# A change to a kernel

A Trainium2 kernel in raw Bass. Each change is traced through the code before it is run; then its result is given, and at the end why.

## The inputs

From the reference program:

~~~python
kernel_name = 'mk_flamingo_gated_d1_seqx_r4_3967c9'
~~~

The reference program's inputs, by name, type and shape:

~~~text
x: float32 [4, 1024, 256]
ctx_1024: float32 [4, 77, 256]
mask_B_ik0: int32 [4]
g_xattn: float32 [1]
g_ffn: float32 [1]
L0_xattn_Wq: float32 [256, 256]
L0_xattn_Wk: float32 [256, 256]
L0_xattn_Wv: float32 [256, 256]
L0_xattn_Wo: float32 [256, 256]
L0_ffn_W1: float32 [1024, 256]
L0_ffn_b1: float32 [1024]
L0_ffn_W2: float32 [256, 1024]
L0_ffn_b2: float32 [256]
~~~

## The kernel

This version passes the check below. Parts that the changes do not touch are left out, as marked.

~~~python
from contextlib import ExitStack
import concourse.bass as bass
from concourse import mybir
F32 = mybir.dt.float32
F32R = mybir.dt.float32r
BF16 = mybir.dt.bfloat16
F16 = mybir.dt.float16
ALU = mybir.AluOpType
ACT = mybir.ActivationFunctionType
AX_X = mybir.AxisListType.X
P = 128
HEADS = 16
EPS = 1e-5
def gated_cross_attention_block(nc, x, ctx, g_xattn, g_ffn, Wq, Wk, Wv, Wo, W1, b1, W2, b2, out):
    B, S, D = x.shape
    NK = ctx.shape[1]
    FF = W1.shape[0]
    DH = D // HEADS
    KT = D // P
    HH = P // DH
    FT = FF // P
    BLK = 512
    NB = B * S // BLK
    BPB = S // BLK
    SUB = BLK // P
    HK = HH * NK
    TH = -(-HK // P)
    NT = KT * TH
    ROWS = [min(P, HK - t * P) for t in range(TH)]
    VH = DH + 1
    HEADS_OF = [(t * P // NK, (t * P + ROWS[t] - 1) // NK + 1) for t in range(TH)]
    NMX = SUB * KT * 2
    MAX_AFTER = [[0, 0, 2], [2, 2, 2], [2, 2, 2], [1, 1, 0]]
    assert sum(map(sum, MAX_AFTER)) == NMX and FT == 2 * SUB
    assert BPB == 2 and NB >= 4 and HK % 2 == 0 and NT % 2 == 0 and FT % 2 == 0
    x_v = x.rearrange("b t d -> (b t) d").rearrange("(n p s) d -> n p (s d)", p=P, s=SUB)
    out_v = out.rearrange("b t d -> (b t) d").rearrange("(n p s) d -> n p (s d)", p=P, s=SUB)
    with ExitStack() as stack:
        def sb(name, shape, dt=F32):
            return stack.enter_context(nc.sbuf_tensor(name, shape, dt))
        def psum(name):
            return stack.enter_context(nc.psum_tensor(name, [P, 512], F32))
        def sem(name):
            return stack.enter_context(nc.semaphore(name))
        ring = [psum("ring0"), psum("ring1")]
        turn = [psum("turn0"), psum("turn1")]
# ... lines 47 to 64 left out
        W1T = sb("W1T", [P, KT, FF], F32R)
        W2T = sb("W2T", [P, FT, D], F32R)
        b1_r = sb("b1_r", [FT, P])
        b1_s = sb("b1_s", [P, FT])
        b2_s = sb("b2_s", [P, D])
        b2_g = sb("b2_g", [P, D])
        gates = sb("gates", [P, 2])
        tg = sb("tg", [P, 2])
        wabs = sb("wabs", [P, 2, FT])
        wsum = sb("wsum", [P, 2])
        wscale = sb("wscale", [P, 2])
        thr = sb("thr", [P, 2, 2])
        ctx_s = sb("ctx_s", [NK, D])
        ctxT = sb("ctxT", [P, KT, NK])
        K_f = sb("K_f", [P, KT, HK])
        K_hi, K_lo = sb("K_hi", [P, KT, HK], F32R), sb("K_lo", [P, KT, HK], F32R)
        Vn = sb("Vn", [NK, 2, D], F16)
        V_s = sb("V_s", [P, TH, 2, KT, HH, VH], F16)
        xb = [sb(f"xb{i}", [P, SUB, D]) for i in range(2)]
        xr = sb("xr", [P, SUB, D])
        stats = [sb(f"stats{i}", [P, SUB, 6]) for i in range(2)]
        lnp = [sb(f"lnp{i}", [P, 6, SUB]) for i in range(2)]
        rstd = [sb(f"rstd{i}", [P, SUB]) for i in range(2)]
        shift = [sb(f"shift{i}", [P, SUB]) for i in range(2)]
        xn = [sb(f"xn{i}", [P, SUB, D]) for i in range(2)]
        xT_hi, xT_lo = sb("xT_hi", [P, KT, BLK], F32R), sb("xT_lo", [P, KT, BLK], F32R)
        qT_hi, qT_lo = sb("qT_hi", [P, KT, BLK], F32R), sb("qT_lo", [P, KT, BLK], F32R)
        nm = sb("nm", [P, SUB, HEADS])
        nmb = sb("nmb", [P, SUB, 2 * HEADS], BF16)
        nmT = sb("nmT", [2 * HEADS, BLK], BF16)
        PR = NT // 2
        probs = sb("probs", [P, PR, BLK])
        p_hi, p_lo = sb("p_hi", [P, NT, BLK], F16), sb("p_lo", [P, NT, BLK], F16)
        rz = [sb(f"rz{i}", [P, HEADS]) for i in range(2)]
        o_s = sb("o_s", [P, SUB, D])
        oT_hi, oT_lo = xT_hi, xT_lo
        x2 = sb("x2", [P, SUB, D])
        x2T_hi, x2T_lo = sb("x2T_hi", [P, KT, BLK], F32R), sb("x2T_lo", [P, KT, BLK], F32R)
        h_f = sb("h_f", [P, FT, BLK])
        w12 = h_f[:, :, :].rearrange("p f n -> p (f n)")
        W1_s = w12[:, 0:FT * D].rearrange("p (f n) -> p f n", n=D)
        W2_s = w12[:, FT * D:].rearrange("p (k n) -> p k n", n=FF)
        h_hi, h_lo = sb("h_hi", [P, FT, BLK], F32R), sb("h_lo", [P, FT, BLK], F32R)
        y = [sb(f"y{i}", [P, SUB, D]) for i in range(2)]
        tneg = y[1][:, :, :].rearrange("p s d -> p (s d)")
        in_x = [sem(f"in_x{i}") for i in range(2)]
        in_r = sem("in_r")
        in_ctx = sem("in_ctx")
        in_wq, in_wk, in_wv, in_wo = sem("in_wq"), sem("in_wk"), sem("in_wv"), sem("in_wo")
        in_w1, in_w2, in_b1, in_b2, in_g = sem("in_w1"), sem("in_w2"), sem("in_b1"), sem("in_b2"), sem("in_g")
        pool_chain = sem("pool_chain")
        ones_set = sem("ones_set")
        tg_set, b2_set = sem("tg_set"), sem("b2_set")
        wq_hi_set, wq_lo_set, wo_hi_set, wo_lo_set = (sem(f"{w}_set") for w in ("wq_hi", "wq_lo", "wo_hi", "wo_lo"))
        wabs_set, wsum_done, thr_step = sem("wabs_set"), sem("wsum_done"), sem("thr_step")
        tneg_set, tern_set = sem("tneg_set"), sem("tern_set")
        wt_done, wt_set = sem("wt_done"), sem("wt_set")
        ctxT_done, ctxT_set, kT_done, k_masked, k_hi_set, k_lo_set = (
            sem(s) for s in ("ctxT_done", "ctxT_set", "kT_done", "k_masked", "k_hi_set", "k_lo_set"))
        vn_done, vn_hi_set, vn_set = sem("vn_done"), sem("vn_hi_set"), sem("vn_set")
        v_done, v_set, v_ones_set = sem("v_done"), sem("v_set"), sem("v_ones_set")
        st_set, half_set, mean_set, sq_set, var_set, ve_set, rstd_set, shift_set, xn_set = (
            [sem(f"{s}{i}") for i in range(2)]
            for s in ("st_set", "half_set", "mean_set", "sq_set", "var_set", "ve_set", "rstd_set", "shift_set", "xn_set"))
        xT_done, xT_hi_set, xT_lo_set = sem("xT_done"), sem("xT_hi_set"), sem("xT_lo_set")
        q_done, q_hi_set, q_lo_set = sem("q_done"), sem("q_hi_set"), sem("q_lo_set")
        mx_done, mx_red, nm_hi_set, nm_set = sem("mx_done"), sem("mx_red"), sem("nm_hi_set"), sem("nm_set")
        nmT_done, nmT_set = sem("nmT_done"), sem("nmT_set")
        s_done, exp_done, p_hi_set, p_lo_set, pv_done, rz_set, o_set = (
            sem(s) for s in ("s_done", "exp_done", "p_hi_set", "p_lo_set", "pv_done", "rz_set", "o_set"))
        oT_done, oT_hi_set, oT_lo_set = sem("oT_done"), sem("oT_hi_set"), sem("oT_lo_set")
        wo_done, x2_set, y_base = sem("wo_done"), sem("x2_set"), sem("y_base")
        x2T_done, x2T_hi_set, x2T_lo_set = sem("x2T_done"), sem("x2T_hi_set"), sem("x2T_lo_set")
        f1_done, gelu_done, h_hi_set, h_lo_set, f2_done, y_set = (
            sem(s) for s in ("f1_done", "gelu_done", "h_hi_set", "h_lo_set", "f2_done", "y_set"))
        y_free = [sem(f"y_free{i}") for i in range(2)]
        N_CONST = 15
        def steps(eng, step):
            step(-1, 1, True, False, False, None, 0)
            step(0, 0, True, True, False, 0, None)
            with eng.Fori(0, (NB - 2) // 2) as i:
                step(2 * i + 1, 1, True, True, True, i, i + 1)
                step(2 * i + 2, 0, True, True, True, i + 1, None)
            step(NB - 1, 1, False, True, True, NB // BPB - 1, None)
            step(NB, 0, False, False, True, None, None)
        block = stack.enter_context(nc.Block())
        @block.sync
        def _(sp):
            sp.dma_start(xb[0][:, :, :], x_v[0].rearrange("p (s d) -> p s d", s=SUB)).then_inc(in_x[0], 16)
            sp.dma_start(ctx_s[:, :], ctx[0]).then_inc(in_ctx, 16)
            for w, w_s, w_in in ((Wq, Wq_s, in_wq), (Wk, Wk_s, in_wk), (Wv, Wv_s, in_wv), (Wo, Wo_s, in_wo)):
                sp.dma_start(w_s[:, :, :], w.rearrange("(k p) n -> p k n", p=P)).then_inc(w_in, 16)
            sp.dma_start(gates[:, 0:1], g_xattn.partition_broadcast(P)).then_inc(in_g, 16)
            sp.dma_start(gates[:, 1:2], g_ffn.partition_broadcast(P)).then_inc(in_g, 16)
            sp.dma_start(b2_s[:, :], b2.partition_broadcast(P)).then_inc(in_b2, 16)
            sp.dma_start(b1_r[:, :], b1.rearrange("(f p) -> f p", p=P)).then_inc(in_b1, 16)
            sp.dma_start(xb[1][:, :, :], x_v[1].rearrange("p (s d) -> p s d", s=SUB)).then_inc(in_x[1], 16)
            sp.dma_start(W1_s[:, :, :], W1.rearrange("(f p) n -> p f n", p=P)).then_inc(in_w1, 16)
            sp.dma_start(W2_s[:, :, :], W2.rearrange("(k p) n -> p k n", p=P)).then_inc(in_w2, 16)
            def step(n, par, a, b, c, own, batch):
                first, second = not b and not c, b and not c
                prep_v = b and par == 0
                if b and a and c:
                    sp.wait_ge(xn_set[0], SUB * n)
                    sp.dma_start(xb[1 - par][:, :, :], x_v[n + 1].rearrange("p (s d) -> p s d", s=SUB)
                                 ).then_inc(in_x[1 - par], 16)
                if b and batch is not None:
                    sp.wait_ge(ctxT_done, batch)
                    sp.dma_start(ctx_s[:, :], ctx[batch]).then_inc(in_ctx, 16)
                if b and c:
                    sp.wait_ge(x2_set, SUB * n)
                if b:
                    sp.dma_start(xr[:, :, :], x_v[n].rearrange("p (s d) -> p s d", s=SUB)).then_inc(in_r, 16)
            steps(sp, step)
            for par in range(2):
                sp.wait_ge(y_free[par], 16 * (NB // 2 + 1))
        @block.gpsimd
        def _(pool):
            done = [0]
            def chain(ins):
                done[0] += 1
                ins.then_inc(pool_chain, 1)
                return done[0]
            def band(t, pattern, width):
                pool.wait_ge(pool_chain, chain(nc.gpsimd.affine_select(
                    out=t, in_=t, pattern=[[-s, c] for s, c in pattern], compare_op=ALU.is_ge, fill=0.0,
                    base=0, channel_multiplier=1)))
                return chain(nc.gpsimd.affine_select(
                    out=t, in_=t, pattern=pattern, compare_op=ALU.is_ge, fill=0.0,
                    base=width - 1, channel_multiplier=-1))
            def diagonal(t, pattern, base):
                return chain(nc.gpsimd.affine_select(
                    out=t, in_=t, pattern=pattern, compare_op=ALU.not_equal, fill=1.0,
                    base=base, channel_multiplier=-1))
# ... lines 199 to 204 left out
            band(kmask[:, :], [[DH, HH]], DH)
            def inverse_deviation(which, blk):
                pool.wait_ge(ve_set[which], blk + 1)
                nc.gpsimd.tensor_tensor(rstd[which][:, :], lnp[which][:, 5, :], neg_half[:, :], ALU.pow
                                        ).then_inc(rstd_set[which], 1)
                pool.wait_ge(mean_set[which], blk + 1)
                pool.wait_ge(rstd_set[which], blk + 1)
                nc.gpsimd.tensor_tensor(shift[which][:, :], lnp[which][:, 3, :], rstd[which][:, :], ALU.mult
                                        ).then_inc(shift_set[which], 1)
            def prepare():
                pool.wait_ge(in_wq, 16)
                pool.wait_ge(wq_hi_set, 1)
                nc.gpsimd.tensor_tensor(Wq_lo[:, :, :], Wq_s[:, :, :], Wq_hi[:, :, :].bitcast(F32), ALU.subtract
                                        ).then_inc(wq_lo_set, 1)
                pool.wait_ge(pool_chain, chain(nc.gpsimd.memset(vmask[:, :, :], 1.0)))
# ... lines 220 to 234 left out
                pool.wait_ge(wo_hi_set, 1)
                nc.gpsimd.tensor_tensor(Wo_lo[:, :, :], Wo_s[:, :, :], Wo_hi[:, :, :].bitcast(F32), ALU.subtract
                                        ).then_inc(wo_lo_set, 1)
                pool.wait_ge(in_b2, 16)
                pool.wait_ge(tg_set, 1)
                nc.gpsimd.tensor_scalar(b2_g[:, :], b2_s[:, :], tg[:, 1:2], None, ALU.mult).then_inc(b2_set, 1)
            def step(n, par, a, b, c, own, batch):
                first, second = not b and not c, b and not c
                prep_v = b and par == 0
                if first:
                    pool.wait_ge(pool_chain, 3)
                    inverse_deviation(0, n + 1)
                if first:
                    prepare()
                if b:
                    for t in range(NT):
                        pool.wait_ge(p_hi_set, NT * n + t + 1)
                        rows = ROWS[t % TH]
                        nc.gpsimd.tensor_tensor(p_lo[:rows, t, :], probs[:rows, t % PR, :], p_hi[:rows, t, :], ALU.subtract
                                                ).then_inc(p_lo_set, 1)
                        if t == 0 and a:
                            inverse_deviation(0, n + 1)
                if c:
                    for f in range(FT - 1):
                        pool.wait_ge(h_hi_set, FT * (n - 1) + f + 1)
                        nc.gpsimd.tensor_tensor(h_lo[:, f, :], h_f[:, f, :], h_hi[:, f, :].bitcast(F32), ALU.subtract
                                                ).then_inc(h_lo_set, 1)
                if b:
                    inverse_deviation(1, n)
                    if second:
                        pool.wait_ge(b2_set, 1)
                    if c:
                        pool.wait_ge(y_free[par], 16 * (own + 1))
                    nc.gpsimd.tensor_tensor(y[par][:, :, :], x2[:, :, :],
                                            b2_g[:, :].unsqueeze(1).broadcast_to([P, SUB, D]), ALU.add
                                            ).then_inc(y_base, 1)
            steps(pool, step)
        @block.scalar
        def _(act):
            def copy(dst, src, done):
                nc.scalar.activation(dst, src, ACT.Copy).then_inc(done, 1)
            def normalize(which, blk, src, transposed):
                act.wait_ge(shift_set[which], blk + 1)
                if transposed:
                    act.wait_ge(transposed, KT * blk)
                for s in range(SUB):
                    nc.scalar.activation(xn[which][:, s, :], src[:, s, :], ACT.Identity, bias=shift[which][:, s:s + 1],
                                         scale=rstd[which][:, s:s + 1]).then_inc(xn_set[which], 1)
            act.wait_ge(in_wq, 16)
            copy(Wq_hi[:, :, :], Wq_s[:, :, :], wq_hi_set)
            act.wait_ge(in_g, 32)
            nc.scalar.activation(tg[:, :], gates[:, :], ACT.Tanh).then_inc(tg_set, 1)
            def step(n, par, a, b, c, own, batch):
                first, second = not b and not c, b and not c
                prep_v = b and par == 0
                def scores(t0, t1):
                    for t in range(t0, t1):
                        rows = ROWS[t % TH]
                        act.wait_ge(s_done, NT * n + t + 1)
                        if c or t >= PR:
                            act.wait_ge(p_lo_set, NT * n + t - PR + 1)
                        nc.scalar.activation(probs[:rows, t % PR, :], ring[t % 2][:rows, :], ACT.Exp
                                             ).then_inc(exp_done, 1)
                def high_part(dst, bank, blk, done, hi_set, h):
                    act.wait_ge(done, KT * blk + h + 1)
                    copy(dst[:, h, :], bank[h][:, :], hi_set)
                def gelu(f):
                    act.wait_ge(f1_done, FT * (n - 1) + f + 1)
                    nc.scalar.activation(h_f[:, f, :], ring[f % 2][:, :], ACT.Gelu, bias=b1_s[:, f:f + 1]
                                         ).then_inc(gelu_done, 1)
                if b:
                    scores(0, 2)
                if c:
                    high_part(x2T_hi, mxb, n - 1, x2T_done, x2T_hi_set, 0)
                if b:
                    scores(2, 3)
                if c:
                    high_part(x2T_hi, mxb, n - 1, x2T_done, x2T_hi_set, 1)
                if b:
                    scores(3, 4)
                if a:
                    normalize(0, n + 1, xb[1 - par], None if first else xT_done)
                if b:
                    scores(4, 6)
                if a:
                    if c:
                        act.wait_ge(wo_done, SUB * n)
                    high_part(xT_hi, turn, n + 1, xT_done, xT_hi_set, 0)
                if b:
                    scores(6, 7)
                if a:
                    high_part(xT_hi, turn, n + 1, xT_done, xT_hi_set, 1)
                if b:
                    scores(7, NT)
                if a:
                    for h in range(KT):
                        if b and h == 0:
                            act.wait_ge(mx_done, NMX * (n + 1))
                        high_part(qT_hi, turn, n + 1, q_done, q_hi_set, h)
                if first:
                    act.wait_ge(in_wo, 16)
                    copy(Wo_hi[:, :, :], Wo_s[:, :, :], wo_hi_set)
                if c:
                    for f in range(FT):
                        gelu(f)
                if b:
                    if a:
                        act.wait_ge(q_done, KT * (n + 2))
                    for h in range(KT):
                        high_part(oT_hi, turn, n, oT_done, oT_hi_set, h)
                    normalize(1, n, x2, x2T_done if c else None)
                if c:
                    act.wait_ge(y_set, SUB * n)
                    act.dma_start(out_v[n - 1].rearrange("p (s d) -> p s d", s=SUB), y[1 - par][:, :, :]
                                  ).then_inc(y_free[1 - par], 16)
                if second:
                    for g in range(4 * KT):
                        act.wait_ge(wt_done, g + 1)
                        dst = W1T[:, g // 2 % KT, g % 2 * 512:g % 2 * 512 + 512] if g < 2 * KT else (
                            W2T[:, :, :].rearrange("p (q f) (k d) -> p k q f d", q=2, k=KT)[:, (g - 2 * KT) // 2, g % 2])
                        src = ring[g % 2][:, :]
                        if g >= 2 * KT:
                            src = src.rearrange("p (f d) -> p f d", d=P)
                        copy(dst, src, wt_set)
                    act.wait_ge(wt_done, 4 * KT + 1)
                    copy(b1_s[:, :], ring[0][:, 0:FT], wt_set)
            steps(act, step)
        @block.vector
        def _(dve):
            def statistics(which, blk, src):
                diff, total, m2, minus_mean, sq, ve = (lnp[which][:, i, :] for i in range(6))
                for s in range(SUB):
                    nc.vector.bn_stats(stats[which][:, s, :], src[:, s, :]).then_inc(st_set[which], 1)
                dve.wait_ge(st_set[which], SUB * (blk + 1))
                even, odd = stats[which][:, :, 0:3], stats[which][:, :, 3:6]
                nc.vector.tensor_tensor(diff, even[:, :, 1], odd[:, :, 1], ALU.subtract).then_inc(half_set[which], 1)
                nc.vector.tensor_tensor(total, even[:, :, 1], odd[:, :, 1], ALU.add).then_inc(half_set[which], 1)
                nc.vector.tensor_tensor(m2, even[:, :, 2], odd[:, :, 2], ALU.add).then_inc(half_set[which], 1)
                dve.wait_ge(half_set[which], 3 * (blk + 1))
                nc.vector.scalar_tensor_tensor(sq, diff, D / 4, diff, ALU.mult, ALU.mult).then_inc(sq_set[which], 1)
                nc.vector.tensor_scalar(minus_mean, total, -0.5, None, ALU.mult).then_inc(mean_set[which], 1)
                dve.wait_ge(sq_set[which], blk + 1)
                nc.vector.tensor_tensor(diff, sq, m2, ALU.add).then_inc(var_set[which], 1)
                dve.wait_ge(var_set[which], blk + 1)
                nc.vector.tensor_scalar(ve, diff, 1.0 / D, EPS, ALU.mult, ALU.add).then_inc(ve_set[which], 1)
            def low_part(dst, hi, bank, blk, hi_set, lo_set, h):
                dve.wait_ge(hi_set, KT * blk + h + 1)
                nc.vector.tensor_tensor(dst[:, h, :], bank[h][:, :], hi[:, h, :].bitcast(F32), ALU.subtract
                                        ).then_inc(lo_set, 1)
            nc.vector.memset(ones[:, :], 1.0).then_inc(ones_set, 1)
            nc.vector.memset(V_s[:, :, :, :, :, :].rearrange("p t w k h c -> p (t w k h c)"), 0.0).then_inc(v_ones_set, 1)
            def step(n, par, a, b, c, own, batch):
                first, second = not b and not c, b and not c
                prep_v = b and par == 0
                def context_T():
                    dve.wait_ge(ctxT_done, batch + 1)
                    if b:
                        dve.wait_ge(vn_done, batch)
                    nc.vector.tensor_copy(ctxT[:, :, :], mxb[0][:, 0:KT * P].rearrange("p (k c) -> p k c", k=KT)[:, :, 0:NK]
                                          ).then_inc(ctxT_set, 1)
                def keys():
                    dve.wait_ge(kT_done, batch + 1)
                    if first:
                        dve.wait_ge(pool_chain, 6)
                    for k in range(KT):
                        src = mxb[1][:, k * P:k * P + NK].unsqueeze(1).broadcast_to([P, HH, NK])
                        msk = kmask[:, :].unsqueeze(2).broadcast_to([P, HH, NK])
                        nc.vector.tensor_tensor(K_f[:, k, :].rearrange("p (h m) -> p h m", h=HH), src, msk, ALU.mult
                                                ).then_inc(k_masked, 1)
                def keys_high():
                    if b:
                        dve.wait_ge(s_done, NT * (n + 1))
                    dve.wait_ge(k_masked, KT * (batch + 1))
                    nc.vector.tensor_copy(K_hi[:, :, :], K_f[:, :, :]).then_inc(k_hi_set, 1)
                def keys_low():
                    dve.wait_ge(k_hi_set, batch + 1)
                    nc.vector.tensor_tensor(K_lo[:, :, :], K_f[:, :, :], K_hi[:, :, :].bitcast(F32), ALU.subtract
                                            ).then_inc(k_lo_set, 1)
                def values():
                    dve.wait_ge(vn_done, own + 1)
                    if c:
                        dve.wait_ge(v_done, TH * own)
                    nc.vector.tensor_copy(Vn[:, 0, :], y_ps[0:NK, 0:D]).then_inc(vn_hi_set, 1)
                    dve.wait_ge(vn_hi_set, own + 1)
                    nc.vector.tensor_tensor(Vn[:, 1, :], y_ps[0:NK, 0:D], Vn[:, 0, :], ALU.subtract
                                            ).then_inc(vn_set, 1)
                def value_rows(t0, t1):
                    for t in range(t0, t1):
                        dve.wait_ge(v_done, TH * own + t + 1)
                        if c and t == 0:
                            dve.wait_ge(pv_done, SUB * n)
                        if second and t == 0:
                            dve.wait_ge(pool_chain, N_CONST)
                            dve.wait_ge(v_ones_set, 1)
                        r = ROWS[t]
                        dst = V_s[:r, t].rearrange("p w k h c -> p (w k) h c")[:, :, :, 0:DH]
                        src = ybank[(t + 1) % 2][:r, :].rearrange("p (w h d) -> p w h d", w=2 * KT, h=HH)
                        msk = vmask[:r, t, :].unsqueeze(1).unsqueeze(3).broadcast_to([r, 2 * KT, HH, DH])
                        nc.vector.tensor_tensor(dst, src, msk, ALU.mult).then_inc(v_set, 1)
                        if second:
                            nc.vector.tensor_copy(V_s[:, t, 0, :, :, DH], vmask[:, t, :].unsqueeze(1).broadcast_to([P, KT, HH])
                                                  ).then_inc(v_ones_set, 1)
                def p_high(t):
                    rows = ROWS[t % TH]
                    dve.wait_ge(exp_done, NT * n + t + 1)
                    if t == 0 and c:
                        dve.wait_ge(pv_done, SUB * n)
                    nc.vector.tensor_copy(p_hi[:rows, t, :], probs[:rows, t % PR, :]).then_inc(p_hi_set, 1)
                def h_high(f):
                    dve.wait_ge(gelu_done, FT * (n - 1) + f + 1)
                    nc.vector.tensor_copy(h_hi[:, f, :], h_f[:, f, :]).then_inc(h_hi_set, 1)
                    if f == FT - 1:
                        dve.wait_ge(h_hi_set, FT * n)
                        nc.vector.tensor_tensor(h_lo[:, f, :], h_f[:, f, :], h_hi[:, f, :].bitcast(F32), ALU.subtract
                                                ).then_inc(h_lo_set, 1)
                def head_outputs(s):
                    dve.wait_ge(pv_done, SUB * n + s + 1)
                    o_v = o_ps[:, 0:HEADS * VH].rearrange("p (h c) -> p h c", c=VH)
                    nc.vector.reciprocal(rz[s % 2][:, :], o_v[:, :, DH]).then_inc(rz_set, 1)
                    dve.wait_ge(rz_set, SUB * n + s + 1)
                    nc.vector.tensor_tensor(
                        o_s[:, s, :].rearrange("p (h d) -> p h d", h=HEADS), o_v[:, :, 0:DH],
                        rz[s % 2][:, :].unsqueeze(2).broadcast_to([P, HEADS, DH]), ALU.mult).then_inc(o_set, 1)
                def maxima(g):
                    s, hh = divmod(g, 2 * KT)
                    dve.wait_ge(mx_done, NMX * (n + 1) + g + 1)
                    nc.vector.tensor_reduce(nm[:, s, hh * (HH // 2):(hh + 1) * (HH // 2)],
                                            mxb[g % 2][:, 0:HK // 2].rearrange("p (h m) -> p h m", m=NK), AX_X, ALU.max,
                                            negate=True).then_inc(mx_red, 1)
                def max_parts():
                    dve.wait_ge(mx_red, NMX * (n + 2))
                    nc.vector.tensor_copy(nmb[:, :, 0:HEADS], nm[:, :, :]).then_inc(nm_hi_set, 1)
                    dve.wait_ge(nm_hi_set, n + 2)
                    nc.vector.tensor_tensor(nmb[:, :, HEADS:], nm[:, :, :], nmb[:, :, 0:HEADS], ALU.subtract
                                            ).then_inc(nm_set, 1)
                def residual(s):
                    dve.wait_ge(wo_done, SUB * n + s + 1)
                    if s == 0:
                        dve.wait_ge(in_r, 16 * (n + 1))
                    if c and s == 0:
                        dve.wait_ge(xn_set[1], SUB * n)
                        dve.wait_ge(y_base, n)
                    nc.vector.scalar_tensor_tensor(x2[:, s, :], ybank[s % 2][:, 0:D], tg[:, 0:1], xr[:, s, :],
                                                   ALU.mult, ALU.add).then_inc(x2_set, 1)
                def mlp_out(s):
                    dve.wait_ge(f2_done, SUB * (n - 1) + s + 1)
                    dve.wait_ge(y_base, n)
                    yv = y[1 - par][:, s, :]
                    nc.vector.scalar_tensor_tensor(yv, ybank[s % 2][:, 0:D], tg[:, 1:2], yv, ALU.mult, ALU.add
                                                   ).then_inc(y_set, 1)
                def weight_sizes():
                    dve.wait_ge(in_w1, 16)
                    nc.vector.tensor_reduce(wabs[:, 0, :], W1_s[:, :, :], AX_X, ALU.add,
                                            apply_absolute_value=True).then_inc(wabs_set, 1)
                    dve.wait_ge(in_w2, 16)
                    nc.vector.tensor_reduce(wabs[:, 1, :], W2_s[:, :, :].rearrange("p k (c d) -> p (k c) d", d=D),
                                            AX_X, ALU.add, apply_absolute_value=True).then_inc(wabs_set, 1)
                def thresholds():
                    dve.wait_ge(wsum_done, 1)
                    nc.vector.tensor_reduce(wsum[:, :], y_ps[:, 0:2 * FT].rearrange("p (w f) -> p w f", w=2),
                                            AX_X, ALU.add).then_inc(thr_step, 1)
                    dve.wait_ge(thr_step, 1)
                    nc.vector.tensor_scalar(wscale[:, :], wsum[:, :], 1.0 / (D * FF), 1e-8, ALU.mult, ALU.max
                                            ).then_inc(thr_step, 1)
                    dve.wait_ge(thr_step, 2)
                    for i, sign in enumerate((0.5, -0.5)):
                        nc.vector.tensor_scalar(thr[:, i, :], wscale[:, :], sign, None, ALU.mult).then_inc(thr_step, 1)
                    dve.wait_ge(thr_step, 4)
                def ternary(w, w_s):
                    flat = w_s[:, :, :].rearrange("p k n -> p (k n)")
                    half = FT * D // 2
                    for i in range(2):
                        part = flat[:, i * half:(i + 1) * half]
                        if w or i:
                            dve.wait_ge(tern_set, 2 * w + i)
                        nc.vector.tensor_scalar(tneg, part, thr[:, 1, w:w + 1], None, ALU.is_lt).then_inc(tneg_set, 1)
                        dve.wait_ge(tneg_set, 2 * w + i + 1)
                        nc.vector.scalar_tensor_tensor(part, part, thr[:, 0, w:w + 1], tneg,
                                                       ALU.is_gt, ALU.subtract).then_inc(tern_set, 1)
                def split(t0, t1):
                    if b:
                        for t in range(t0, t1):
                            p_high(t)
                if a:
                    dve.wait_ge(in_x[1 - par], 16 * ((own if batch is None else batch) + 1))
                    statistics(0, n + 1, xb[1 - par])
                split(0, 2)
                if c:
                    low_part(x2T_lo, x2T_hi, mxb, n - 1, x2T_hi_set, x2T_lo_set, 0)
                if c:
                    low_part(x2T_lo, x2T_hi, mxb, n - 1, x2T_hi_set, x2T_lo_set, 1)
                split(2, 4)
                if batch is not None:
                    context_T()
                if prep_v:
                    values()
                split(4, 6)
                if a:
# ... lines 533 to 537 left out
                split(6, 7)
                if batch is not None:
                    keys()
                if prep_v:
# ... lines 542 to 549 left out
                if a:
                    for h in range(KT):
                        low_part(qT_lo, qT_hi, turn, n + 1, q_hi_set, q_lo_set, h)
                if batch is not None:
                    keys_high()
                if second:
                    thresholds()
                    ternary(0, W1_s)
                if a or b:
                    g = 0
                    for r in range(SUB):
                        for i in range(2):
                            if a:
                                for _ in range(MAX_AFTER[r][i]):
                                    maxima(g)
                                    g += 1
                            if c:
                                h_high(2 * r + i)
                        if a:
                            for _ in range(MAX_AFTER[r][2]):
                                maxima(g)
                                g += 1
                        if b:
                            head_outputs(r)
                else:
                    for f in range(FT):
                        h_high(f)
                if a:
                    max_parts()
                if batch is not None:
                    keys_low()
                if c:
                    mlp_out(0)
                if b:
                    for h in range(KT):
                        low_part(oT_lo, oT_hi, turn, n, oT_hi_set, oT_lo_set, h)
                if a:
                    dve.wait_ge(nmT_done, n + 2)
                    nc.vector.tensor_copy(nmT[:, :], mxb[0][0:2 * HEADS, 0:BLK // 2].bitcast(BF16)).then_inc(nmT_set, 1)
                if c:
                    mlp_out(1)
                if b:
                    for s in range(SUB):
                        residual(s)
                    dve.wait_ge(x2_set, SUB * (n + 1))
                    statistics(1, n, x2)
                if c:
                    mlp_out(2)
                if c:
                    mlp_out(3)
                if first:
                    weight_sizes()
                if second:
                    ternary(1, W2_s)
            steps(dve, step)
        @block.tensor
        def _(pe):
            def transposes(src, src_set, bank, blk, done):
                for h in range(KT):
                    for s in range(SUB):
                        if h == 0:
                            pe.wait_ge(src_set, SUB * blk + s + 1)
                        ins = nc.tensor.transpose(bank[h][:, s * P:(s + 1) * P], src[:, s, h * P:(h + 1) * P], ident[:, :])
                    ins.then_inc(done, 1)
            def three(out_, a_hi, a_lo, b_hi, b_lo, first, last):
                nc.tensor.matmul(out_, a_hi, b_hi, start=first, stop=False)
                nc.tensor.matmul(out_, a_lo, b_hi, start=False, stop=False)
                return nc.tensor.matmul(out_, a_hi, b_lo, start=False, stop=last)
            def step(n, par, a, b, c, own, batch):
                first, second = not b and not c, b and not c
                prep_v = b and par == 0
                def scores(t0, t1):
                    for t in range(t0, t1):
                        h, i = divmod(t, TH)
                        rows = ROWS[i]
                        if t == 0:
                            pe.wait_ge(nmT_set, n + 1)
                            pe.wait_ge(k_lo_set, own + 1)
                            pe.wait_ge(q_lo_set, KT * (n + 1))
                        if t >= 2:
                            pe.wait_ge(exp_done, NT * n + t - 1)
                        elif c and batch is not None:
                            pe.wait_ge(wt_set, 4 * KT + 1)
                        cols = slice(i * P, i * P + rows)
                        o = ring[t % 2][:rows, :]
                        nc.tensor.matmul(o, K_hi[:, h, cols], qT_hi[:, h, :], start=True, stop=False)
                        nc.tensor.matmul(o, K_hi[:, h, cols], qT_lo[:, h, :], start=False, stop=False)
                        nc.tensor.matmul(o, K_lo[:, h, cols], qT_hi[:, h, :], start=False, stop=False)
                        nc.tensor.matmul(o, headsel[:, h, cols], nmT[:, :], start=False, stop=True).then_inc(s_done, 1)
                def query():
                    pe.wait_ge(xT_lo_set, KT * (n + 2))
                    if first:
                        pe.wait_ge(wq_lo_set, 1)
                    for h in range(KT):
                        cols = slice(h * P, (h + 1) * P)
                        for k in range(KT):
                            ins = three(turn[h][:, :], Wq_hi[:, k, cols], Wq_lo[:, k, cols], xT_hi[:, k, :], xT_lo[:, k, :],
                                        k == 0, k == KT - 1)
                        ins.then_inc(q_done, 1)
                def context_T():
                    pe.wait_ge(in_ctx, 16 * (batch + 1))
                    if c:
                        pe.wait_ge(x2T_lo_set, KT * n)
                    for k in range(KT):
                        ins = nc.tensor.transpose(mxb[0][:, k * P:k * P + NK], ctx_s[:, k * P:(k + 1) * P],
                                                  ident[0:NK, 0:NK])
                    ins.then_inc(ctxT_done, 1)
                def keys():
                    pe.wait_ge(ctxT_set, batch + 1)
                    if first:
                        pe.wait_ge(in_wk, 16)
                    for h in range(KT):
                        for k in range(KT):
                            ins = nc.tensor.matmul(mxb[1][:, h * P:h * P + NK], Wk_s[:, k, h * P:(h + 1) * P],
                                                   ctxT[:, k, 0:NK], start=(k == 0), stop=(k == KT - 1))
                    ins.then_inc(kT_done, 1)
                def values():
                    if second:
                        pe.wait_ge(in_wv, 16)
                    if c:
                        pe.wait_ge(y_set, SUB * (n - 1))
                    for k in range(KT):
                        ins = nc.tensor.matmul(y_ps[0:NK, 0:D], ctxT[:, k, :], Wv_s[:, k, :],
                                               start=(k == 0), stop=(k == KT - 1))
                    ins.then_inc(vn_done, 1)
                def value_rows(t0, t1):
                    if t0 == 0:
                        pe.wait_ge(vn_set, own + 1)
                        if second:
                            pe.wait_ge(pool_chain, N_CONST)
                    for t in range(t0, t1):
                        if t >= 2:
                            pe.wait_ge(v_set, TH * own + t - 1)
                        nc.tensor.matmul(ybank[(t + 1) % 2][:ROWS[t], :], keysel[:, t * P:t * P + ROWS[t]],
                                         Vn[:, :, :].rearrange("m w d -> m (w d)"), start=True, stop=True
                                         ).then_inc(v_done, 1)
                def mlp_in(f):
                    if f == 0:
                        pe.wait_ge(x2T_lo_set, KT * n)
                    if f >= 2:
                        pe.wait_ge(gelu_done, FT * (n - 1) + f - 1)
                    elif b:
                        pe.wait_ge(exp_done, NT * n + NT - 1 + f)
# ... lines 693 to 731 left out
                def project(s):
# ... lines 733 to 739 left out
                    else:
                        pe.wait_ge(x2_set, SUB * n + s - 1)
                    cols = slice(s * P, (s + 1) * P)
                    for k in range(KT):
# ... lines 744 to 748 left out
                def mlp_out(s):
                    if s == 0:
                        pe.wait_ge(h_lo_set, FT * n)
                    elif s == 1:
                        if b:
                            pe.wait_ge(o_set, SUB * (n + 1))
                    elif b:
                        pe.wait_ge(x2_set, SUB * n + s + 1)
                    else:
                        pe.wait_ge(y_set, SUB * (n - 1) + s - 1)
                    cols = slice(s * P, (s + 1) * P)
                    for f in range(FT):
                        for part in (h_hi, h_lo):
                            ins = nc.tensor.matmul(ybank[s % 2][:, 0:D], part[:, f, cols], W2T[:, f, :],
                                                   start=(f == 0 and part is h_hi), stop=(f == FT - 1 and part is h_lo))
                    ins.then_inc(f2_done, 1)
                def ternary_T():
                    for g in range(4 * KT):
                        if g < 2:
                            pe.wait_ge(exp_done, NT)
                        else:
                            pe.wait_ge(wt_set, g - 1)
                        pe.wait_ge(tern_set, 2 if g < 2 * KT else 4)
                        for j in range(4):
                            if g < 2 * KT:
# ... lines 774 to 781 left out
                    pe.wait_ge(wt_set, 4 * KT - 1)
                    nc.tensor.transpose(ring[0][:, 0:FT], b1_r[:, :], ident[0:FT, 0:FT]).then_inc(wt_done, 1)
                def max_transposes():
                    pe.wait_ge(nm_set, n + 2)
                    if first:
                        pe.wait_ge(pool_chain, N_CONST)
                    for s in range(SUB):
                        ins = nc.tensor.transpose(mxb[0][0:2 * HEADS, s * P // 2:(s + 1) * P // 2].bitcast(BF16),
                                                  nmb[:, s, :], ident_b[:, :])
                    ins.then_inc(nmT_done, 1)
# ... lines 792 to 866 left out
_INS = ["x", "ctx_1024", "mask_B_ik0", "g_xattn", "g_ffn", "L0_xattn_Wq", "L0_xattn_Wk", "L0_xattn_Wv", "L0_xattn_Wo",
        "L0_ffn_W1", "L0_ffn_b1", "L0_ffn_W2", "L0_ffn_b2"]
def kernel(**inputs):
# ... lines 870 to 875 left out
    for name in _INS:
# ... lines 877 to 880 left out
        args.append(nc.dram_tensor(f"in_{name}_dram", a.shape, _mybir.dt.from_np(a.dtype), kind="ExternalInput").ap())
    shape = inputs["x"].shape
    args.append(nc.dram_tensor("out_dram", shape, _mybir.dt.float32, kind="ExternalOutput").ap())
# ... lines 884 to 887 left out
~~~

## The check

Each version is built for the chip and then run in the instruction-level simulator with its race detector on. The run must end, and the outputs must be finite and agree with the reference within bounds. A version can fail by a data race, a semaphore race, a deadlock, NaN or inf, wrong values, a read of memory that it has not written, or a refusal by the build. The simulator fills memory that was never written with NaN and refuses most reads of bytes that still belong to an earlier tile. The race detector takes semaphore waits and drains, with what follows from them, as order. Queue order serves between TensorE's matmuls and transposes, except in the row-tile case below; on another engine it does not order a compute instruction's write after an earlier compute instruction's read, whatever the distance. It also counts as data races, when nothing orders them, two engines on one PSUM bank and 32-partition quadrant, reads included; two matmuls from different row tiles of one tiling mode into one bank and quadrant; and two Pool instructions in which different Q7 cores both read or both write the same 16 partitions, the cores being counted from each operand's start partition. A wait on an engine's compute instruction covers its earlier compute instructions. Most reads of SBUF or PSUM bytes last written under another tensor's name are refused, padding included.

## Change 1, to the kernel above

~~~diff
--- before.py
+++ after.py
@@ -31,6 +31,7 @@
     HEADS_OF = [(t * P // NK, (t * P + ROWS[t] - 1) // NK + 1) for t in range(TH)]
     NMX = SUB * KT * 2
     MAX_AFTER = [[0, 0, 2], [2, 2, 2], [2, 2, 2], [1, 1, 0]]
+    LOW_ON_VECTOR = (2, 5, 7)
     assert sum(map(sum, MAX_AFTER)) == NMX and FT == 2 * SUB
     assert BPB == 2 and NB >= 4 and HK % 2 == 0 and NT % 2 == 0 and FT % 2 == 0
     x_v = x.rearrange("b t d -> (b t) d").rearrange("(n p s) d -> n p (s d)", p=P, s=SUB)
@@ -84,6 +85,7 @@
         xr = sb("xr", [P, SUB, D])
         stats = [sb(f"stats{i}", [P, SUB, 6]) for i in range(2)]
         lnp = [sb(f"lnp{i}", [P, 6, SUB]) for i in range(2)]
+        table = sb("table", [1, 4])
         rstd = [sb(f"rstd{i}", [P, SUB]) for i in range(2)]
         shift = [sb(f"shift{i}", [P, SUB]) for i in range(2)]
         xn = [sb(f"xn{i}", [P, SUB, D]) for i in range(2)]
@@ -115,6 +117,7 @@
         pool_chain = sem("pool_chain")
         ones_set = sem("ones_set")
         tg_set, b2_set = sem("tg_set"), sem("b2_set")
+        table_set = sem("table_set")
         wq_hi_set, wq_lo_set, wo_hi_set, wo_lo_set = (sem(f"{w}_set") for w in ("wq_hi", "wq_lo", "wo_hi", "wo_lo"))
         wabs_set, wsum_done, thr_step = sem("wabs_set"), sem("wsum_done"), sem("thr_step")
         tneg_set, tern_set = sem("tneg_set"), sem("tern_set")
@@ -255,7 +258,9 @@
                         if t == 0 and a:
                             inverse_deviation(0, n + 1)
                 if c:
-                    for f in range(FT - 1):
+                    for f in range(FT):
+                        if f in LOW_ON_VECTOR:
+                            continue
                         pool.wait_ge(h_hi_set, FT * (n - 1) + f + 1)
                         nc.gpsimd.tensor_tensor(h_lo[:, f, :], h_f[:, f, :], h_hi[:, f, :].bitcast(F32), ALU.subtract
                                                 ).then_inc(h_lo_set, 1)
@@ -280,6 +285,9 @@
                 for s in range(SUB):
                     nc.scalar.activation(xn[which][:, s, :], src[:, s, :], ACT.Identity, bias=shift[which][:, s:s + 1],
                                          scale=rstd[which][:, s:s + 1]).then_inc(xn_set[which], 1)
+            def fetch_table(func, fetched):
+                act.wait_ge(table_set, fetched + 1)
+                nc.scalar.activation(table[:, 1:2], table[:, 0:1], func).then_inc(table_set, 1)
             act.wait_ge(in_wq, 16)
             copy(Wq_hi[:, :, :], Wq_s[:, :, :], wq_hi_set)
             act.wait_ge(in_g, 32)
@@ -302,6 +310,9 @@
                     act.wait_ge(f1_done, FT * (n - 1) + f + 1)
                     nc.scalar.activation(h_f[:, f, :], ring[f % 2][:, :], ACT.Gelu, bias=b1_s[:, f:f + 1]
                                          ).then_inc(gelu_done, 1)
+                def h_high(f):
+                    act.wait_ge(gelu_done, FT * (n - 1) + f + 1)
+                    copy(h_hi[:, f, :], h_f[:, f, :], h_hi_set)
                 if b:
                     scores(0, 2)
                 if c:
@@ -326,6 +337,8 @@
                     high_part(xT_hi, turn, n + 1, xT_done, xT_hi_set, 1)
                 if b:
                     scores(7, NT)
+                if c:
+                    fetch_table(ACT.Gelu, 2 * n - 2)
                 if a:
                     for h in range(KT):
                         if b and h == 0:
@@ -335,8 +348,13 @@
                     act.wait_ge(in_wo, 16)
                     copy(Wo_hi[:, :, :], Wo_s[:, :, :], wo_hi_set)
                 if c:
-                    for f in range(FT):
+                    gelu(0)
+                    for f in range(1, FT):
                         gelu(f)
+                        h_high(f - 1)
+                    h_high(FT - 1)
+                    if b:
+                        fetch_table(ACT.Exp, 2 * n - 1)
                 if b:
                     if a:
                         act.wait_ge(q_done, KT * (n + 2))
@@ -361,10 +379,10 @@
             steps(act, step)
         @block.vector
         def _(dve):
-            def statistics(which, blk, src):
+            def subtile_statistics(which, s, src):
+                nc.vector.bn_stats(stats[which][:, s, :], src[:, s, :]).then_inc(st_set[which], 1)
+            def statistics(which, blk):
                 diff, total, m2, minus_mean, sq, ve = (lnp[which][:, i, :] for i in range(6))
-                for s in range(SUB):
-                    nc.vector.bn_stats(stats[which][:, s, :], src[:, s, :]).then_inc(st_set[which], 1)
                 dve.wait_ge(st_set[which], SUB * (blk + 1))
                 even, odd = stats[which][:, :, 0:3], stats[which][:, :, 3:6]
                 nc.vector.tensor_tensor(diff, even[:, :, 1], odd[:, :, 1], ALU.subtract).then_inc(half_set[which], 1)
@@ -381,6 +399,7 @@
                 dve.wait_ge(hi_set, KT * blk + h + 1)
                 nc.vector.tensor_tensor(dst[:, h, :], bank[h][:, :], hi[:, h, :].bitcast(F32), ALU.subtract
                                         ).then_inc(lo_set, 1)
+            nc.vector.memset(table[:, :], 0.0).then_inc(table_set, 1)
             nc.vector.memset(ones[:, :], 1.0).then_inc(ones_set, 1)
             nc.vector.memset(V_s[:, :, :, :, :, :].rearrange("p t w k h c -> p (t w k h c)"), 0.0).then_inc(v_ones_set, 1)
             def step(n, par, a, b, c, own, batch):
@@ -440,13 +459,10 @@
                     if t == 0 and c:
                         dve.wait_ge(pv_done, SUB * n)
                     nc.vector.tensor_copy(p_hi[:rows, t, :], probs[:rows, t % PR, :]).then_inc(p_hi_set, 1)
-                def h_high(f):
-                    dve.wait_ge(gelu_done, FT * (n - 1) + f + 1)
-                    nc.vector.tensor_copy(h_hi[:, f, :], h_f[:, f, :]).then_inc(h_hi_set, 1)
-                    if f == FT - 1:
-                        dve.wait_ge(h_hi_set, FT * n)
-                        nc.vector.tensor_tensor(h_lo[:, f, :], h_f[:, f, :], h_hi[:, f, :].bitcast(F32), ALU.subtract
-                                                ).then_inc(h_lo_set, 1)
+                def h_low(f):
+                    dve.wait_ge(h_hi_set, FT * (n - 1) + f + 1)
+                    nc.vector.tensor_tensor(h_lo[:, f, :], h_f[:, f, :], h_hi[:, f, :].bitcast(F32), ALU.subtract
+                                            ).then_inc(h_lo_set, 1)
                 def head_outputs(s):
                     dve.wait_ge(pv_done, SUB * n + s + 1)
                     o_v = o_ps[:, 0:HEADS * VH].rearrange("p (h c) -> p h c", c=VH)
@@ -517,7 +533,9 @@
                             p_high(t)
                 if a:
                     dve.wait_ge(in_x[1 - par], 16 * ((own if batch is None else batch) + 1))
-                    statistics(0, n + 1, xb[1 - par])
+                    for s in range(SUB):
+                        subtile_statistics(0, s, xb[1 - par])
+                    statistics(0, n + 1)
                 split(0, 2)
                 if c:
                     low_part(x2T_lo, x2T_hi, mxb, n - 1, x2T_hi_set, x2T_lo_set, 0)
@@ -563,17 +581,19 @@
                                 for _ in range(MAX_AFTER[r][i]):
                                     maxima(g)
                                     g += 1
-                            if c:
-                                h_high(2 * r + i)
+                            if c and 2 * r + i - 1 in LOW_ON_VECTOR:
+                                h_low(2 * r + i - 1)
                         if a:
                             for _ in range(MAX_AFTER[r][2]):
                                 maxima(g)
                                 g += 1
                         if b:
                             head_outputs(r)
+                        if c and r == SUB - 1:
+                            h_low(FT - 1)
                 else:
-                    for f in range(FT):
-                        h_high(f)
+                    for f in LOW_ON_VECTOR:
+                        h_low(f)
                 if a:
                     max_parts()
                 if batch is not None:
@@ -589,10 +609,13 @@
                 if c:
                     mlp_out(1)
                 if b:
-                    for s in range(SUB):
-                        residual(s)
-                    dve.wait_ge(x2_set, SUB * (n + 1))
-                    statistics(1, n, x2)
+                    for s in range(SUB + 1):
+                        if s < SUB:
+                            residual(s)
+                        if s:
+                            dve.wait_ge(x2_set, SUB * n + s)
+                            subtile_statistics(1, s - 1, x2)
+                    statistics(1, n)
                 if c:
                     mlp_out(2)
                 if c:
~~~

### Trace

1. The diff in order.
   - `LOW_ON_VECTOR = (2, 5, 7)` is a Python tuple.
   - `table` is a new `[1, 4]` F32 tensor in SBUF.
   - `table_set` is a new semaphore.
   - Pool's `h_lo` loop skips f = 2, 5, 7.
   - ACT gains `fetch_table`, which reads `table[:, 0:1]`, writes `table[:, 1:2]` and waits on and increments `table_set`.
   - ACT gains `h_high`, which reads `h_f`, writes `h_hi` and increments `h_hi_set`. ACT interleaves it with `gelu`, with a fetch before and after.
   - `statistics` is split, so the `bn_stats` calls move to the callers.
   - Vector gains a memset of `table`. Its `h_high` is replaced by `h_low`, which waits on `h_hi_set` and increments `h_lo_set`.
   - Vector's interleave in the maxima loop changes.
   - Residuals alternate with `bn_stats` on `x2`.

2. Counts on `h_hi_set` and `h_lo_set`. `assert ... FT == 2 * SUB` gives FT = 8.
   - ACT runs gelu(0), then for f = 1..7 gelu(f) and h_high(f-1), then h_high(7). That is eight increments of `h_hi_set` per block, in order f = 0..7.
   - Pool handles f = 0, 1, 3, 4, 6, which is five increments of `h_lo_set`.
   - Vector tests `2 * r + i - 1`, which runs -1, 0, 1, 2, 3, 4, 5, 6 and hits 2 and 5. `if c and r == SUB - 1: h_low(FT - 1)` adds 7, so there are three.
   - 5 + 3 = 8, matching PE's `pe.wait_ge(h_lo_set, FT * n)`.
   - At n = NB both a and b are false, so the `else` branch runs 2, 5, 7: three again. At n = 0, c is false on all engines, so there are none.

3. Could the two incrementing engines meet PE's wait with a later block's increments? An `h_lo_set` increment of the next block needs `h_hi_set` of that block, hence its gelu. That gelu waits on `f1_done` from PE, and PE issues those matmuls only after passing the earlier `h_lo_set` wait. The full sum is therefore the only way to meet the wait. `h_hi_set` has a single incrementing engine. No semaphore race here.

4. `h_f` now has an ACT reader and an ACT writer. Queue order does not cover a write after an earlier read on ACT. Does gelu(f) of block n race with h_high(f) of block n-1?
   - The read increments `h_hi_set`, and h_lo(f) on Pool or Vector waits `FT * (n - 1) + f + 1`.
   - Its increment is part of PE's `FT * n` wait, and the next `f1_done` follows on PE.
   - ACT's `act.wait_ge(f1_done, ...)` precedes the new gelu, so the chain closes for every f. The Pool and Vector readers of `h_f` close the same way.
   - The read after write inside one block is closed by `act.wait_ge(gelu_done, FT * (n - 1) + f + 1)`.

5. Writes into `h_hi` and `h_lo`. The earlier readers are PE's `mlp_out` matmuls and the h_lo subtractions.
   - ACT's h_high follows a wait on this block's `f1_done`. A wait on a PE instruction covers its earlier ones, the old `mlp_out` reads included, and those had waited for the subtractions.
   - Vector's h_low(2) waits for `h_hi_set` and inherits that order, as do the Pool writes.
   - `h_hi` stays F32R and is written by a Copy activation from an F32 SBUF operand, the same form as `Wq_hi`. `h_lo` subtracts whatever was stored, so the rounding remains paired.

6. Ring banks. `scores` t < 2 on PE has no direct wait for the previous gelu reads of `ring`. Previously Vector's wait on `gelu_done` carried this. Now h_low(7) needs `h_hi_set` at the block's total, reached only after `act.wait_ge(gelu_done, ...)` for f = 7. PE's `FT * n` wait then carries it, so the removed Vector waits are replaced.

7. What else on Vector used the removed `gelu_done` waits, especially before head_outputs(0), where no h step now stands?
   - `o_s` is guarded by `pv_done`, which follows the previous step's transposes on PE.
   - `rz[s % 2]` is rewritten two subtiles later. aside, the `attend` body is left out, but this order does not use `gelu_done`: Vector had waited only for `rz_set`, and the reuse of `o_ps` through `o_set` is not changed by the diff.
   - `nm` is rewritten after the previous step's `dve.wait_ge(nmT_done, n + 2)`, which follows PE's `nm_set` wait.
   - `oT_lo` aliases `xT_lo` and waits for `oT_hi_set`. ACT issues that copy after `act.wait_ge(q_done, KT * (n + 2))`.
   - `K_lo` is behind the `s_done` wait in `keys_high`.
   Nothing is left open by the removal.

8. Does the new order hang?
   - h_low(2) sits at r = 1, i = 1 and needs h_high(2), which ACT issues after gelu(3). The old h_high(3) in that slot needed gelu(3) too.
   - h_low(5) at r = 3, i = 0 needs gelu(6), again as that slot needed before.
   - h_low(7) needs gelu(7), but now stands behind head_outputs(3), which waits for `pv_done` at SUB*n + 4. If PE placed mlp_out(0) before the last attention subtile, PE would wait for h_low(7) while Vector waited for PE.
   - The PE step body is in left-out lines 792 to 866. The printed facts are that mlp_out(1) waits `o_set, SUB * (n + 1)`, so the last subtile precedes mlp_out(1), and that Vector's own order has head_outputs(3) before mlp_out(0). Those lines agree with attention first but do not prove it. It stays a residual risk.
   - ACT's added copies wait only on ACT's own gelu, so PE's `gelu_done` waits are still reached. Pool's f = 6 needs gelu(7).

9. `table_set` by hand. The memset gives 1.
   - n = 1: the Gelu fetch has `fetched = 0`, waits 1 and gives 2. The Exp fetch has `fetched = 1`, waits 2 and gives 3.
   - n = 2: it waits 3 and 4, giving 5. A middle n waits 2n-1 and 2n.
   - n = NB: it waits 2NB-1 after 2(NB-1)+1 = 2NB-1 increments. b is false, so there is no Exp fetch.
   - The memset is Vector's first instruction, and it alone can reach 1. Each later wait needs every earlier increment. The wait also orders the two writes of `table[:, 1:2]`.
   - Column 0 is written under its own name and is 0.0, so Exp gives 1 and Gelu gives 0, both finite and unused.
   - Growth is 16 bytes plus padding, too small for a sum.

10. Statistics on `x2`. Loop at n = 0: s = 0 runs residual(0). s = 1 runs residual(1), then waits `x2_set` 1 and reads subtile 0. s = 4 waits 4 and reads subtile 3.
   - residual(s-1) is increment SUB*n + s, so each read is ordered. A middle n adds 4n on both sides.
   - `stats[1]` is rewritten after the previous call waited for `half_set` 3*(blk+1), covering diff, total and m2. The previous `x2` reads were covered by `st_set`.
   - Pool's use of `minus_mean` and `ve` precedes normalize(1, n-1), and `dve.wait_ge(xn_set[1], SUB * n)` at residual(0) covers it.
   - For `which` 0 the order is unchanged.

11. PSUM and port rules. The new ACT copies and Vector h_low touch SBUF only. Residual reads of `ybank` keep `wo_done`, and PE's rewrite keeps `x2_set`. Pool's operands all start at the same partition, so no Q7 core overlap arises.

12. Weighing. No printed line shows a fault. The riskiest new access is gelu overwriting `h_f` after ACT's own h_high read, closed by `pe.wait_ge(h_lo_set, FT * n)` followed by `act.wait_ge(f1_done, ...)`. The one open point is where unseen PE code puts mlp_out(0) relative to the last attention subtile; a wrong order there would hang. The forecast is a pass.

Verdict before the run: it passes the check (chance of passing: 88 in 100).

### Result

The version passed the check.

## Why change 1 passed

A near version deadlocked:

~~~text
DeadlockException: Deadlock detected!
simulate(): machine quiescent with 8 timeline(s) still parked — deadlock:
  Core 0: ACT waits for an instruction of its own.
  The program has branches, so an instruction said to be still to come may never run.
  Core 0: ACT is stuck at I-674 (Activation, kernel.py:291): exp_table (Sem118) is 0 and must be >= 1. ACT I-674 (Activation, kernel.py:291) would add 1, but ACT is stuck at it; 2 more instructions would add to it.
  Core 0: PE is stuck at I-2830 (EventSemaphore, just before kernel.py:774): oT_lo_set (Sem182) is 2 and must be >= 4. DVE I-1487 (TensorTensor, kernel.py:406) would add 1, but DVE is stuck at it; 5 more instructions would add to it.
[cut]
~~~

From that version to this one (the hunks that bear on the fault; 2 others are left out):

~~~diff
--- before.py
+++ after.py
@@ -286,13 +286,7 @@
                     nc.scalar.activation(xn[which][:, s, :], src[:, s, :], ACT.Identity, bias=shift[which][:, s:s + 1],
                                          scale=rstd[which][:, s:s + 1]).then_inc(xn_set[which], 1)
-            def fetch_exp(blk):
-                if blk is not None:
-                    act.wait_ge(exp_table, blk)
-                nc.scalar.activation(table[:, 2:3], table[:, 0:1], ACT.Exp).then_inc(exp_table, 1)
-            def fetch_gelu(blk):
-                if blk is not None:
-                    act.wait_ge(gelu_table, blk)
-                nc.scalar.activation(table[:, 3:4], table[:, 0:1], ACT.Gelu).then_inc(gelu_table, 1)
-            act.wait_ge(table_zero, 1)
+            def fetch_table(func, fetched):
+                act.wait_ge(table_set, fetched + 1)
+                nc.scalar.activation(table[:, 1:2], table[:, 0:1], func).then_inc(table_set, 1)
             act.wait_ge(in_wq, 16)
             copy(Wq_hi[:, :, :], Wq_s[:, :, :], wq_hi_set)
@@ -361,5 +355,5 @@
                     h_high(FT - 1)
                     if b:
-                        fetch_exp(n)
+                        fetch_table(ACT.Exp, 2 * n - 1)
                 if b:
                     if a:
@@ -406,5 +400,5 @@
                 nc.vector.tensor_tensor(dst[:, h, :], bank[h][:, :], hi[:, h, :].bitcast(F32), ALU.subtract
                                         ).then_inc(lo_set, 1)
-            nc.vector.memset(table[:, :], 0.0).then_inc(table_zero, 1)
+            nc.vector.memset(table[:, :], 0.0).then_inc(table_set, 1)
             nc.vector.memset(ones[:, :], 1.0).then_inc(ones_set, 1)
             nc.vector.memset(V_s[:, :, :, :, :, :].rearrange("p t w k h c -> p (t w k h c)"), 0.0).then_inc(v_ones_set, 1)
~~~

The easiest place to break is the first Exp fetch, because ACT waits there on a semaphore that ACT itself must raise. `act.wait_ge(table_set, fetched + 1)` holds because the Vector memset of `table` supplies the first increment. At n = 1 the Gelu fetch waits for 1 and makes 2, and `fetch_table(ACT.Exp, 2 * n - 1)` waits for 2 and makes 3. Each later wait equals the count already issued, up to 2·NB − 1 at n = NB.

In the near version `fetch_exp(n)` runs first at n = 1 and waits for `exp_table` ≥ 1. The memset raises `table_zero` instead, and in the printed hunks only `fetch_exp` raises `exp_table`. It skips its wait only when `blk` is None, and here `blk` is `n`, so the increment comes after the wait. The message says this: `exp_table` is 0, must be ≥ 1, and I-674 "would add 1, but ACT is stuck at it".

ACT therefore never reaches the `oT_hi` copies. DVE is stuck at I-1487 in `low_part`, and PE waits for `oT_lo_set` ≥ 4 with 2 present. With KT = 2 that is the second block, n = 1. The deciding rule comes from the code and the message: a wait cannot be met by an increment that its own queue issues only after it.

On a chip. No chip run of this version is shown, and a pass in the simulator leaves that open.

The trace in hindsight. The forecast was right. Step 9 decided it: it counted `table_set` from the memset through n = 1, n = 2 and n = NB, which is exactly the count that the near version gets wrong. Step 8 left one doubt open, whether PE puts `mlp_out(0)` after the last attention subtile; the pass shows that the order does not hang in the simulator. Steps 3 to 8 rested partly on PE's order in left-out lines. Step 12 named the `h_f` overwrite as the riskiest access, while the neighbouring failure was in the fetch count of step 9.

To carry over. When an engine waits on a semaphore that it also increments, count the value at the first call in the first step where it runs, and name the instruction ahead of that wait that supplies it.
